# A change to a kernel

A Trainium2 kernel in raw Bass for eight cores. Each change is traced through the code before it is run; then its result is given, and at the end why.

## The inputs

From the reference program:

~~~python
kernel_name = 'mk_audio_tower_d1_tok_audfeat512_r4_e449c4'
~~~

The reference program's inputs, by name, type and shape, before any split over the cores:

~~~text
x: float32 [128, 125, 40]
L0_tok_W: float32 [128, 200]
L0_tok_b: float32 [128]
L0_tok_gamma: float32 [128]
L0_tok_beta: float32 [128]
L0_attn_W_dq: float32 [128, 64]
L0_attn_W_uq: float32 [64, 128]
L0_attn_W_qr: float32 [64, 16]
L0_attn_W_dkv: float32 [128, 85]
L0_attn_W_ukv: float32 [85, 256]
L0_attn_W_kr: float32 [128, 16]
L0_attn_W_o: float32 [128, 128]
L0_attn_q_ln_g: float32 [64]
L0_attn_q_ln_b: float32 [64]
L0_attn_kv_ln_g: float32 [85]
L0_attn_kv_ln_b: float32 [85]
L0_ffn_gate_Wk: float32 [128, 128]
L0_ffn_gate_bk: float32 [128]
L0_ffn_expert_queries: float32 [8, 128]
L0_ffn_Wqkv: float32 [8, 384, 128]
L0_ffn_bqkv: float32 [8, 384]
L0_ffn_Wo: float32 [8, 128, 128]
L0_ffn_bo: float32 [8, 128]
L0_ffn_g1: float32 [8, 128]
L0_ffn_be1: float32 [8, 128]
L0_ffn_W1: float32 [8, 512, 128]
L0_ffn_bf1: float32 [8, 512]
L0_ffn_W2: float32 [8, 128, 512]
L0_ffn_bf2: float32 [8, 128]
L0_ffn_g2: float32 [8, 128]
L0_ffn_be2: float32 [8, 128]
~~~

## The kernel

This version passes the check below. Parts that the changes do not touch are left out, as marked.

~~~python
from contextlib import ExitStack
import concourse.bass as bass
import concourse.mybir as mybir
import numpy as np
ALU = mybir.AluOpType
ACT = mybir.ActivationFunctionType
AX = mybir.AxisListType
F32 = mybir.dt.float32
BF16 = mybir.dt.bfloat16
CORES = 8
B, T_IN, D_IN, CTX = 128, 125, 40, 5
B_CORE = B // CORES
T = T_IN - CTX + 1
D = 128
H, DH = 8, 16
G = 4
NQ = B_CORE // G
STAT_GROUPS = B // G
C = G * T
E, F = 8, 512
FC = F // D
QP, KVP = D // 2, 2 * D // 3
# ... lines 23 to 25 left out
PAIRS = ((0, 0), (0, 1), (0, 2), (1, 0), (1, 1), (2, 0))
STACK = len(PAIRS) * DH
STACK_M = STACK + H
# ... lines 29 to 35 left out
HP = 32
HG = 4
UNITS = E + 1
STEPS = UNITS * G
# ... lines 40 to 49 left out
MLA_CONSTS = (
# ... lines 51 to 58 left out
def build_program(nc, args, x_dram, out):
    with ExitStack() as ctx:
        def sb(name, cols, dt=F32):
            return ctx.enter_context(nc.sbuf_tensor(name, [128, cols], dt))
        class Signal:
            all = []
            def __init__(self, name, per_group=1):
                self.sem = ctx.enter_context(nc.semaphore(name))
                self.n = per_group
                Signal.all.append(self)
            def at(self, q, k):
                return q * self.n + (self.n + k)
        log_sums, recip = sb("log_sums", 2 * T), sb("recip", 2 * T)
        const = {name: recip if name == "causal" else sb(name, n) for name, n in CONSTS}
        c_ = const
        ident, tri, rope_tab = const["ident"], const["tri"], const["rope_tab"]
        col = {n: const["cols"][:, i:i + 1] for i, n in enumerate(COLS)}
        ident_b = sb("ident_b", D, BF16)
        causal_b = sb("causal_b", 2 * T, BF16)
        minus_half = sb("minus_half", 2 * G)
        x1T = sb("x1T", E * C)
        x_slot = [x1T[0:X_ROWS, i * X_COLS:(i + 1) * X_COLS] for i in range(X_SLOTS)]
        bn = sb("bn", 8)
        h_tok, x_tok, z_tok, s_tok, xbo = (sb(n, G * D) for n in ("h_tok", "x_tok", "z_tok", "s_tok", "xbo"))
        h1_tok, acc = sb("h1_tok", G * D), sb("acc", G * D)
        x0T, xT = sb("x0T", C), sb("xT", C)
        y2, yT = sb("y2", C), [sb("yT0", C), sb("yT1", C)]
        z_cat = sb("z_cat", G * CAT)
        q_part, k_part = ([[sb(f"{n}{i}{j}", C, BF16) for j in range(3)] for i in range(2)]
                          for n in ("q_part", "k_part"))
        q_left, k_left = sb("q_left", C), sb("k_left", C)
        q_stack, k_stack = ([sb(f"{n}{i}", H * C, BF16) for i in range(2)] for n in ("q_stack", "k_stack"))
        rotary, rotary_left = sb("rotary", C), sb("rotary_left", C)
        r_part = [sb(f"r_part{j}", C, BF16) for j in range(3)]
        conv_stats = q_left[:, 0:STAT_GROUPS * 6]
# ... lines 94 to 100 stand in the diff
        a_st6, a_mv, a_veps, a_rstd = (
            sb(n, 2 * G * k) for n, k in (("a_st6", 6), ("a_mv", 2), ("a_veps", 1), ("a_rstd", 1)))
        g_max, g_sum, g_rec = sb("g_max", G), sb("g_sum", G), sb("g_rec", G)
        g_d, g_e, g_p, g_rank, g_mask = (sb(n, G * E) for n in ("g_d", "g_e", "g_p", "g_rank", "g_mask"))
        gated, rg = sb("gated", G * E), sb("rg", G)
        own_relu = [sb(f"own_relu{i}", C) for i in range(NQ)]
        other_relu = [h1T[:, i * C:(i + 1) * C] for i in range(SETS)]
        expert_ctx = [h1T[:, 0:C], h1T[:, C:2 * C]]
        mla_ctx = sb("mla_ctx", C)
# ... lines 110 to 115 left out
        psum = ctx.enter_context(nc.psum_tensor("psum", [128, 8, 512], F32))
        def signals(names, per_group=1):
            return [Signal(n, per_group) for n in names.split()]
        (conv_consts, mla_consts, expert_consts, ffn_consts, zeroed, setup_dve,
         setup_pe, setup_rs, bias_done, half_done, half_sent, unit_rows) = (
            ctx.enter_context(nc.semaphore(n))
            for n in ("conv_consts", "mla_consts", "expert_consts", "ffn_consts", "zeroed", "setup_dve", "setup_pe",
                      "setup_rs", "bias_done", "half_done", "half_sent", "unit_rows"))
        s_conv, s_relu, s_bnst = ([Signal(f"{n}{i}") for i in range(SETS)] for n in ("s_conv", "s_relu", "s_bnst"))
        s_x = [Signal(f"s_x{i}", 16) for i in range(X_SLOTS)]
        rotary_in = Signal("rotary_in", 2 * 16 * len(PAIRS))
        (hbn_done, h_out, hbnT_done, z0_done, z0T_done, x0T_done,
         catT_done,
         catT_out, mla_v, rope_proj, rope_mul, rotary_done, r_top, r_rest, r_mid, r_low,
         h1_done, z1_done, z1T_done, xT_done) = signals(
# ... lines 131 to 133 left out
        a_stats, a_aggr, a_veps_done, a_rstd_done = signals("a_stats a_aggr a_veps_done a_rstd_done", 4)
        cat_done, zcat_done = signals("cat_done zcat_done", 2)
        (keys_done, keys_out, gscore_done, gd_done, ge_done, gated_done, gTT_done, gT_done, be2_done,
         acc_init) = signals("keys_done keys_out gscore_done gd_done ge_done gated_done gTT_done gT_done be2_done acc_init")
        gchain = Signal("gchain", 13)
        v_proj = Signal("v_proj", E)
        q_proj, k_proj, v_out, wo_done = signals("q_proj k_proj v_out wo_done", UNITS)
        q_top, q_rest, q_mid, q_low = signals("q_top q_rest q_mid q_low", UNITS)
        k_top, k_rest, k_mid, k_low = signals("k_top k_rest k_mid k_low", UNITS)
        stacking = 16 * len(PAIRS)
        q_in, k_in = ([Signal(f"{n}0", stacking * (1 + E // 2)), Signal(f"{n}1", stacking * (E // 2))]
                      for n in ("q_in", "k_in"))
# ... lines 146 to 153 stand in the diff
        (down_done, gelu2_done, y_done, yT_done, stats2_done, aggr2_done, veps2_done, rstd2_done, rg_done, w_done,
         acc_done) = signals("down_done gelu2_done y_done yT_done stats2_done aggr2_done veps2_done rstd2_done "
                             "rg_done w_done acc_done", E)
        out_sent = Signal("out_sent", 16)
# ... lines 158 to 161 left out
        def bank(i, parts=128, cols=C):
            return psum[0:parts, i, 0:cols]
        def bank_tok(i, b):
            return psum[0:T, i, b * D:(b + 1) * D]
# ... lines 166 to 170 left out
        def parity(unit):
            return 0 if unit == 0 else (unit - 1) % 2
        def stack_count(unit):
            return stacking * (1 if unit == 0 else (unit - 1) // 2 + 1 + (1 - parity(unit)))
        def head(stack, h, b, rows):
            return stack[0:rows, h * C + b * T:h * C + (b + 1) * T]
        def qk_bias(unit, side):
            return col["zero"] if unit == 0 else ecol(("bq", "bk")[side], unit - 1)
        def rows_of(unit, with_max):
            return STACK_R if unit == 0 else STACK_M if with_max else STACK
        def steps_before(unit):
            return {0: -G, 1: G, 2: 0}.get(unit, (unit - 1) * G)
        def step_list(q, ahead):
            steps = [(q, e + 1, b, (e + 1) * G + b) for e in range(E) for b in range(G)]
# ... lines 185 to 192 left out
        def rest(eng, q, unit, side):
            top_, done, parts, left = ((q_top, q_rest, q_part, q_left), (k_top, k_rest, k_part, k_left))[side]
            eng.wait_ge(top_.sem, top_.at(q, unit + 1))
            eng.tensor_tensor(left[:, :], left[:, :], parts[parity(unit)][0][:, :],
                               ALU.subtract).then_inc(done.sem, 1)
        def low(eng, q, unit, side):
            mid_, done, parts, left = ((q_mid, q_low, q_part, q_left), (k_mid, k_low, k_part, k_left))[side]
            eng.wait_ge(mid_.sem, mid_.at(q, unit + 1))
            par = parity(unit)
            eng.tensor_tensor(parts[par][2][:, :], left[:, :], parts[par][1][:, :],
                               ALU.subtract).then_inc(done.sem, 1)
# ... lines 204 to 207 left out
        def _(sp):
            def load_consts(names, sem):
                for name, _ in names:
                    sp.dma_start(const[name][:, :], args[name]).then_inc(sem, 16)
            for i in range(STAT_GROUPS // X_GROUPS):
                if i >= X_SLOTS:
                    last = (i - X_SLOTS + 1) * X_GROUPS - 1
                    sp.wait_ge(s_conv[last % SETS].sem, s_conv[last % SETS].at(last // SETS, 1))
                sp.dma_start(x_slot[i % X_SLOTS], x_dram[:, i * X_COLS:(i + 1) * X_COLS]).then_inc(s_x[i % X_SLOTS].sem, 16)
                if i >= X_SLOTS - 1:
                    load_consts(MLA_CONSTS[i - X_SLOTS + 1:i - X_SLOTS + 2], mla_consts)
            load_consts(MLA_CONSTS[i - X_SLOTS + 2:], mla_consts)
            load_consts(EXPERT_CONSTS, expert_consts)
            load_consts(FFN_CONSTS, ffn_consts)
            def stack_up(q, unit):
# ... lines 223 to 228 stand in the diff
                    for side, parts, stack, ready, arrived in sides:
                        sp.wait_ge(ready[part].sem, ready[part].at(q, unit + 1))
                        sp.nop(nofuse=True)
                        for i, pair in enumerate(PAIRS):
                            if pair[side] == part:
                                sp.dma_start(stack[par][i:STACK:len(PAIRS), :],
                                             parts[par][part][:, :]).then_inc(arrived[par].sem, 16)
            def stack_rotary(n):
                sp.wait_ge(b_done.sem, b_done.at(n, -STEPS + G))
                sp.nop(nofuse=True)
                for part, ready in enumerate((r_top, r_mid, r_low)):
                    sp.wait_ge(ready.sem, ready.at(n, 1))
                    sp.nop(nofuse=True)
                    for side, stack in enumerate((q_stack[0], k_stack[0])):
                        for i, pair in enumerate(PAIRS):
                            if pair[side] == part:
                                sp.dma_start(stack[STACK_M + i:STACK_R:len(PAIRS), :],
                                             r_part[part][side * HP:side * HP + ROPE, :]).then_inc(rotary_in.sem, 16)
            def send(q, lo, hi, sem):
                sp.dma_start(out[q * G + lo:q * G + hi, :, :].rearrange("g t d -> t g d"),
# ... lines 249 to 254 left out
            def turn(q, ahead):
# ... lines 256 to 261 left out
                if ahead:
                    sp.wait_ge(acc_done.sem, acc_done.at(q, E))
                    send(q, 0, G, out_sent.sem)
                else:
                    sp.wait_ge(half_done, 1)
                    send(q, 0, G // 2, half_sent)
                    sp.wait_ge(acc_done.sem, acc_done.at(q, E))
                    send(q, G // 2, G, out_sent.sem)
            all_turns(sp, first, turn)
            sp.wait_ge(half_sent, 16)
            sp.wait_ge(out_sent.sem, out_sent.at(NQ - 1, 16))
        @block.tensor
        def _(pe):
            def conv(g):
                x = x_slot[g // X_GROUPS % X_SLOTS].rearrange("p (s t) -> p s t", t=X_SEQ)
                first_seq, shift = g % X_GROUPS * G, 0
                for j, n in enumerate(SHIFTS):
                    m = pe.matmul(bank(g % SETS), c_["conv_w"][0:n * D_IN, j * D:(j + 1) * D],
# ... lines 280 to 291 left out
            pe.wait_ge(mla_consts, 16 * len(MLA_CONSTS))
            def value_bias():
                for e in range(E):
                    m = pe.matmul(psum[:, 2 + e // 4, (e % 4) * D:(e % 4 + 1) * D], ecol("bv", e).to_broadcast([128, 128]),
                                  wslice("wo", e), start=True, stop=True)
                m.then_inc(setup_pe, 1)
            def score_max(q, unit, b, step):
                par, mla, n = parity(unit), unit == 0, rows_of(unit, False)
                if b == 0:
                    pe.wait_ge(q_in[par].sem, q_in[par].at(q, stack_count(unit)))
# ... lines 302 to 320 stand in the diff
                    at = psum[0:T, 2 + half, 0:C]
                    pe.wait_ge(freed.sem, freed.at(q, step))
                    for h in range(HG):
                        m = pe.matmul(at[:, h * T:(h + 1) * T], head(k_stack[par], half * HG + h, b, n),
                                      head(q_stack[par], half * HG + h, b, n), start=h == 0, stop=True,
                                      skip_group_check=True)
                    if mla:
                        m = pe.matmul(at, ident_b[0:T, 0:T],
# ... lines 329 to 334 stand in the diff
                    pe.wait_ge(v_out.sem, v_out.at(q, unit + 1))
                pe.wait_ge(exp_done.sem, exp_done.at(q, step + 1))
                if b % 2 == 0:
                    pe.wait_ge(norm_done.sem, norm_done.at(q, step // 2))
                pe.nop(nofuse=True)
                for part in range(2):
                    for g in range(2):
                        for j in range(H // 2):
                            h = 2 * j + g
                            at = (b * H + h) * HP - g * DH
                            of = v_one[par][0:T, at:at + HP] if part == 0 else ones[0:T, (1 - g) * DH:(1 - g) * DH + HP]
                            col_at = (2 * part + b % 2) * T
                            m = pe.matmul(psum[HP * j:HP * (j + 1), 7, col_at:col_at + T], of,
                                          probs[b % 2][0:T, h * T:(h + 1) * T], start=g == 0, stop=g == 1,
                                          skip_group_check=True)
# ... lines 350 to 355 left out
            def to_feature(src, i, signal, parts=D, base=0, width=D):
                for b in range(G):
                    m = pe.transpose(psum[0:parts, i, b * T:(b + 1) * T],
# ... lines 359 to 365 left out
            def project(w, src, i, signal, k=D, m=D, off=0):
                ins = pe.matmul(bank(i, m), w[0:k, off:off + m], src[0:k, :], start=True, stop=True)
                if signal is not None:
                    ins.then_inc(signal.sem, 1)
# ... lines 370 to 394 left out
            def a_rope(n):
                pe.wait_ge(catT_out.sem, catT_out.at(n, 1))
                pe.nop(nofuse=True)
                for k, src, rows in ((0, cqT, QP), (1, x0T, D)):
                    for i in range(2):
                        m = pe.matmul(psum[HP * k:HP * (k + 1), 6 - 2 * i, 0:C],
                                      c_["mla_rope"][0:rows, (2 * k + i) * HP:(2 * k + i + 1) * HP], src[0:rows, :],
                                      start=True, stop=True, skip_group_check=True)
                m.then_inc(rope_proj.sem, 1)
            def a_q(n, i):
                project(c_["mla_uq"], cqT, i, q_proj, k=QP)
            def a_k(n, i):
                project(c_["mla_uk"], ckvT, i, k_proj, k=KVP)
            def a_v(n):
                pe.wait_ge(q_top.sem, q_top.at(n, 1))
                for b in range(G):
                    m = pe.matmul(bank_tok(4, b), seq(ckvT, b, KVP), c_["mla_uv"][0:KVP, :], start=True, stop=True)
# ... lines 412 to 415 left out
            def first():
# ... lines 417 to 424 left out
                a_rope(0)
                pe.wait_ge(rotary_done.sem, rotary_done.at(0, 1))
# ... lines 427 to 437 stand in the diff
                        weigh(0, 0, b - 1, b - 1)
                weigh(0, 0, G - 1, G - 1)
# ... lines 440 to 445 left out
                proj_v(0, 0, 5)
                proj_q(0, 1, 4)
# ... lines 448 to 453 stand in the diff
            def turn(q, ahead):
                n = q + 1
                steps = step_list(q, ahead)
                def more(e, b):
# ... lines 458 to 471 left out
                    if e == 0:
                        if b == 0:
                            pe.wait_ge(w_done.sem, w_done.at(q, 0))
                            project(c_["gate_w"], xT, 6, keys_done)
                        if b == 1:
                            pe.wait_ge(keys_out.sem, keys_out.at(q, 1))
                            for i in range(G):
                                m = pe.matmul(psum[0:T, 6, i * E:(i + 1) * E], seq(keysT, i), c_["gate_q"][:, :],
# ... lines 480 to 520 left out
                    if ahead:
# ... lines 522 to 533 left out
                                (a_catT if e == 4 else a_rope)(n)
                        if (e, b) == (E - 1, 1):
# ... lines 536 to 542 stand in the diff
                        pe.wait_ge(w_done.sem, w_done.at(q, -1))
                    if i:
                        weigh(*steps[i - 1])
                    more(unit - 1 if unit else E, b)
                weigh(*steps[-1])
# ... lines 548 to 562 left out
                def behind(e):
# ... lines 564 to 577 left out
                    elif e == 6:
                        proj_k(n, 1, i)
# ... lines 580 to 586 stand in the diff
                for c in range(FC):
                    up(0, c)
# ... lines 589 to 591 left out
                for e in range(E):
                    for c in range(FC):
# ... lines 594 to 599 left out
                            m.then_inc(down_done.sem, 1)
                        if e + 1 < E:
# ... lines 602 to 611 stand in the diff
            all_turns(pe, first, turn)
        @block.scalar
        def _(act):
# ... lines 615 to 617 left out
            for name, _ in CONV_CONSTS:
                act.dma_start(const[name][:, :], args[name]).then_inc(conv_consts, 16)
            act.wait_ge(conv_consts, 16 * len(CONV_CONSTS))
            for g in range(STAT_GROUPS):
                i, p = divmod(g, SETS)
                act.wait_ge(s_conv[p].sem, s_conv[p].at(i, 1))
# ... lines 624 to 629 stand in the diff
                    act.wait_ge(ready.sem, ready.at(q, step + 1))
                    act.activation(probs[b % 2][0:T, half * C:(half + 1) * C], psum[0:T, 2 + half, 0:C], ACT.Exp,
                                   scale=MLA_SCALE if unit == 0 else EXP_SCALE).then_inc(done.sem, 1)
            def reciprocals(q, unit, b, step):
                if b % 2 == 0:
                    return
                pair = step // 2
                act.wait_ge(av_done.sem, av_done.at(q, step + 1))
                act.wait_ge(rec_done.sem, rec_done.at(q, pair))
                act.activation(log_sums[:, :], psum[:, 7, 2 * T:4 * T], ACT.Ln).then_inc(log_done.sem, 1)
# ... lines 640 to 642 left out
            def top(q, unit, side, i):
                par = parity(unit)
                proj, done, parts, left, low, arrived = ((q_proj, q_top, q_part, q_left, q_low, q_in),
                                                         (k_proj, k_top, k_part, k_left, k_low, k_in))[side]
                act.wait_ge(proj.sem, proj.at(q, unit + 1))
                act.wait_ge(low.sem, low.at(q, unit))
                act.activation(left[:, :], bank(i), ACT.Identity, bias=qk_bias(unit, side))
                act.wait_ge(arrived[par].sem, arrived[par].at(q, stack_count(unit) - stacking))
                act.activation(parts[par][0][:, :], bank(i), ACT.Identity,
                               bias=qk_bias(unit, side)).then_inc(done.sem, 1)
            def mid(q, unit, side):
                rest, done, parts, left = ((q_rest, q_mid, q_part, q_left), (k_rest, k_mid, k_part, k_left))[side]
                act.wait_ge(rest.sem, rest.at(q, unit + 1))
                act.activation(parts[parity(unit)][1][:, :], left[:, :], ACT.Copy).then_inc(done.sem, 1)
            def r_tops(n):
                act.wait_ge(rotary_done.sem, rotary_done.at(n, 1))
                act.wait_ge(rotary_in.sem, rotary_in.at(n, 0))
                act.activation(r_part[0][0:2 * HP, :], rotary[0:2 * HP, :], ACT.Copy).then_inc(r_top.sem, 1)
            def r_mids(n):
                act.wait_ge(r_rest.sem, r_rest.at(n, 1))
                act.activation(r_part[1][0:2 * HP, :], rotary_left[0:2 * HP, :], ACT.Copy).then_inc(r_mid.sem, 1)
            def v_copy(par, i):
                act.activation(v_one[par][0:T, :].rearrange("p (c x) -> p c x", x=HP)[:, :, 0:DH],
                               psum[0:T, i, :].rearrange("p (c x) -> p c x", x=DH), ACT.Copy).then_inc(v_out.sem, 1)
# ... lines 667 to 670 left out
            def a_h_tok(n):
                act.wait_ge(hbnT_done.sem, hbnT_done.at(n, 1))
                act.activation(h_tok[0:T, :], psum[0:T, 6, :], ACT.Copy).then_inc(h_out.sem, 1)
            def a_x0T(n):
                act.wait_ge(z0T_done.sem, z0T_done.at(n, 1))
                act.activation(x0T[:, :], bank(6), ACT.Copy).then_inc(x0T_done.sem, 1)
            def a_latents(n):
                act.wait_ge(catT_done.sem, catT_done.at(n, 1))
                act.activation(cqT[0:QP, :], bank(6, QP), ACT.Identity, bias=col["q_b"][0:QP], scale=col["q_g"][0:QP])
# ... lines 680 to 685 left out
            def a_xT_out(n, i):
                act.wait_ge(z1T_done.sem, z1T_done.at(n, 1))
                act.activation(xT[:, :], bank(i), ACT.Copy).then_inc(xT_done.sem, 1)
            def first():
# ... lines 690 to 692 left out
                act.wait_ge(mla_consts, 16 * len(MLA_CONSTS))
# ... lines 694 to 697 left out
                top(0, 0, 0, 5)
                top(0, 0, 1, 7)
                mid(0, 0, 0)
                mid(0, 0, 1)
# ... lines 702 to 708 stand in the diff
                reciprocals(0, 0, G - 1, G - 1)
                a_xT_out(0, 5)
                top(0, 1, 0, 6)
                top(0, 1, 1, 7)
                v_evac(0, 0, 5)
                mid(0, 1, 0)
                mid(0, 1, 1)
                top(0, 2, 0, 4)
# ... lines 717 to 722 stand in the diff
                def x1_out(e):
                    act.wait_ge(zsT_done.sem, zsT_done.at(q, e + 1))
                    act.activation(x1T[:, e * C:(e + 1) * C], bank(5), ACT.Identity, bias=ecol("be1", e),
                                   scale=ecol("g1", e)).then_inc(x1T_done.sem, 1)
                def more_mids(e, b):
                    after = (q, e + 3) if e + 2 < E else (n, 0)
                    if (e + 2 < E or ahead and e + 2 == E) and b in (1, 2):
                        mid(*after, b - 1)
# ... lines 731 to 739 stand in the diff
                        act.wait_ge(keys_done.sem, keys_done.at(q, 1))
                        act.activation(keysT[:, :], bank(6), ACT.Identity, bias=col["gate_b"]).then_inc(keys_out.sem, 1)
# ... lines 742 to 744 left out
                    if (e, b) == (6, 2):
                        act.wait_ge(gTT_done.sem, gTT_done.at(q, 1))
                        act.activation(gT[0:E, :], bank(4, E), ACT.Copy).then_inc(gT_done.sem, 1)
# ... lines 748 to 754 left out
                        r_mids(n)
                    if ahead and (e, b) == (E - 1, 1):
# ... lines 757 to 762 stand in the diff
                    if i:
                        reciprocals(*steps[i - 1])
# ... lines 765 to 767 left out
                reciprocals(*steps[-1])
# ... lines 769 to 778 left out
                for e in range(E):
# ... lines 780 to 789 left out
                    if ahead:
                        i = 7 - e % 2
                        if e == 2:
                            a_xT_out(n, i)
                        if 3 <= e < 7:
# ... lines 795 to 800 stand in the diff
            for t_ in v_one:
                dve.memset(t_[:, :], 0.0)
            for t_ in neg_max:
# ... lines 804 to 811 left out
            dve.wait_ge(mla_consts, 16 * len(MLA_CONSTS))
            dve.tensor_copy(ident_b[:, :], ident[:, :])
# ... lines 814 to 826 left out
            def norm_stats(q, k, sources, tiles, sigs):
# ... lines 828 to 830 left out
                for i, src in enumerate(sources):
                    ins = dve.bn_stats(t_st[0:T, 6 * i:6 * i + 6], src)
                ins.then_inc(s_stats.sem, 1)
                dve.wait_ge(s_stats.sem, s_stats.at(q, k))
                dve.nop(nofuse=True)
                for i in range(m):
                    ins = dve.bn_aggr(t_mv[0:T, 2 * i:2 * i + 2], t_st[0:T, 6 * i:6 * i + 6])
                ins.then_inc(s_aggr.sem, 1)
# ... lines 839 to 841 left out
            def standardize(pairs, t_mv, t_rstd):
                for i, (dst, src) in enumerate(pairs):
                    ins = dve.tensor_scalar(dst, src, t_mv[0:T, 2 * i:2 * i + 1], t_rstd[0:T, i:i + 1],
                                            ALU.subtract, ALU.mult)
                return ins
            ahead_tiles, ahead_sigs = (a_st6, a_mv, a_veps), (a_stats, a_aggr, a_veps_done, a_rstd_done)
            tiles = (st6, mv, veps)
# ... lines 849 to 871 stand in the diff
                dst = mla_ctx if unit == 0 else expert_ctx[(unit - 1) % 2]
                dve.wait_ge(rec_done.sem, rec_done.at(q, step // 2 + 1))
                if unit >= 3:
                    dve.wait_ge(wo_done.sem, wo_done.at(q, unit - 1))
                dve.tensor_tensor(dst[:, (b - 1) * T:(b + 1) * T], psum[:, 7, 0:2 * T], recip[:, :],
# ... lines 877 to 886 left out
            def cat_pairs(half, i):
                return [(z_cat[0:T, (2 * half + k) * CAT + o:(2 * half + k) * CAT + o + w],
                         psum[0:T, i, k * CAT + o:k * CAT + o + w])
                        for k in range(2) for o, w in ((0, QP), (QP, KVP))]
            def half_of(tile, half):
                n = tile.shape[1] // 2
                return tile[:, half * n:(half + 1) * n]
            def a_norm1(n, half, i):
                dve.wait_ge(cat_done.sem, cat_done.at(n, half + 1))
                norm_stats(n, 2 + half, [p[1] for p in cat_pairs(half, i)], [half_of(t_, half) for t_ in ahead_tiles],
                           ahead_sigs)
            def a_norm1_out(n, half, i):
                dve.wait_ge(a_rstd_done.sem, a_rstd_done.at(n, 2 + half))
                standardize(cat_pairs(half, i), half_of(a_mv, half), half_of(a_rstd, half)).then_inc(zcat_done.sem, 1)
# ... lines 901 to 909 left out
            def a_r_rest(n):
                dve.wait_ge(r_top.sem, r_top.at(n, 1))
                dve.wait_ge(r_low.sem, r_low.at(n, 0))
                dve.tensor_tensor(rotary_left[0:2 * HP, :], rotary[0:2 * HP, :], r_part[0][0:2 * HP, :],
                                  ALU.subtract).then_inc(r_rest.sem, 1)
            def a_norm2(n, i):
                dve.wait_ge(wo_done.sem, wo_done.at(n, 1))
                dve.tensor_tensor(h1_tok[0:T, :], psum[0:T, i, :], h_tok[0:T, :], ALU.add).then_inc(h1_done.sem, 1)
# ... lines 918 to 922 left out
            def first():
# ... lines 924 to 930 left out
                rest(dve, 0, 0, 1)
                low(dve, 0, 0, 1)
# ... lines 933 to 935 left out
                for i in range(2):
                    half = const["bo_rows"][:, i * 4 * D:(i + 1) * 4 * D]
                    m = dve.tensor_tensor(half, psum[:, 2 + i, :], half, ALU.add)
# ... lines 939 to 952 stand in the diff
                for unit in (1, 2):
                    rest(dve, 0, unit, 1)
# ... lines 955 to 963 stand in the diff
                count = [0]
                def link(ins):
                    count[0] += 1
                    ins.then_inc(gchain.sem, 1)
# ... lines 968 to 970 left out
                per_tok = lambda t_: t_[0:T, :].rearrange("p (b o) -> p b o", o=1).to_broadcast([T, G, E])
                def gate_scores():
                    dve.wait_ge(gscore_done.sem, gscore_done.at(q, 1))
                    sc = psum[0:T, 6, 0:G * E].rearrange("p (b e) -> p b e", b=G)
# ... lines 975 to 981 left out
                def gate_rank():
                    p_j = g_p[0:T, :].rearrange("p (b o j) -> p b o j", b=G, o=1).to_broadcast([T, G, E, E])
                    p_e = g_p[0:T, :].rearrange("p (b e o) -> p b e o", b=G, o=1).to_broadcast([T, G, E, E])
# ... lines 985 to 988 left out
                    lower = tri[0:T, :].rearrange("p (o e j) -> p o e j", o=1, e=E).to_broadcast([T, G, E, E])
# ... lines 990 to 1000 left out
                def residual(e):
                    dve.wait_ge(wo_done.sem, wo_done.at(q, e + 2))
                    dve.wait_ge(xbo_done.sem, xbo_done.at(q, e + 1))
                    dve.tensor_tensor(s_tok[0:T, :], psum[0:T, 6, :], xbo[0:T, :], ALU.add).then_inc(res_done.sem, 1)
# ... lines 1005 to 1010 left out
                    dve.wait_ge(zsT_done.sem, zsT_done.at(q, e))
                    standardize([(tok(z_tok, b), tok(s_tok, b)) for b in range(G)], mv, rstd).then_inc(zs_done.sem, 1)
# ... lines 1013 to 1021 stand in the diff
                        a_r_rest(n)
# ... lines 1023 to 1030 left out
                    if (e, b) == (7, 0):
                        dve.wait_ge(be2_done.sem, be2_done.at(q, 1))
                        dve.wait_ge(out_sent.sem, out_sent.at(q, 0))
                        dve.tensor_tensor(acc[0:T, :], psum[0:T, 6, :], h1_tok[0:T, :],
# ... lines 1035 to 1046 left out
                for i, (qq, unit, b, step) in enumerate(steps):
                    if i + 2 < len(steps):
# ... lines 1049 to 1056 stand in the diff
                    residual(E - 1)
                    first_norm(E - 1)
                    first_norm_out(E - 1)
                def second_norm(e):
# ... lines 1061 to 1068 left out
                    for b in range(G):
                        ins = dve.scalar_tensor_tensor(tok(w_tok, b), bank_tok(i, b), mv[0:T, 2 * b:2 * b + 1], g2,
                                                       ALU.subtract, ALU.mult)
                    ins.then_inc(w_done.sem, 1)
                def second_norm_out(e):
# ... lines 1074 to 1076 left out
                    for b in range(G):
                        ins = dve.scalar_tensor_tensor(tok(acc, b), tok(w_tok, b), rg[0:T, b:b + 1], tok(acc, b),
                                                       ALU.mult, ALU.add)
                        if q == NQ - 1 and e == E - 1 and b == G // 2 - 1:
                            ins.then_inc(half_done, 1)
                    ins.then_inc(acc_done.sem, 1)
                for e in range(E):
                    if ahead and e == 1:
                        a_norm2(n, 7)
                    if e:
# ... lines 1087 to 1092 stand in the diff
                    dve.tensor_tensor(yT[e % 2][:, :], y2[:, :], x1T[:, e * C:(e + 1) * C],
                                      ALU.add).then_inc(y_done.sem, 1)
                    if ahead and e == 1:
                        a_norm2_out(n)
# ... lines 1097 to 1109 stand in the diff
        def _(pool):
            for signal in Signal.all:
                pool.nop(nofuse=True).then_inc(signal.sem, signal.n)
            pool.wait_ge(mla_consts, 16 * len(MLA_CONSTS))
            for i, stack in enumerate(k_stack):
                pool.tensor_copy(stack[STACK:STACK_M, :].rearrange("p (h c) -> p h c", h=H),
# ... lines 1116 to 1123 stand in the diff
            def power(q, k, m, src, dst, veps_sig, rstd_sig):
# ... lines 1125 to 1130 stand in the diff
            def r_lows(n):
                pool.wait_ge(r_mid.sem, r_mid.at(n, 1))
                pool.tensor_tensor(r_part[2][0:2 * HP, :], rotary_left[0:2 * HP, :], r_part[1][0:2 * HP, :],
                                   ALU.subtract).then_inc(r_low.sem, 1)
            def first():
                for k in range(3):
                    ahead_power(0, k)
# ... lines 1138 to 1147 stand in the diff
                def more(e, b):
                    after = (q, e + 3) if e + 2 < E else (n, 0)
# ... lines 1150 to 1176 stand in the diff
                if ahead:
                    ahead_power(n, 3)
# ... lines 1179 to 1184 stand in the diff
            all_turns(pool, first, turn)
def layouts(n):
    f = np.float32
    def rows(*parts, cols):
        out = np.zeros((128, cols), f)
        at = 0
# ... lines 1191 to 1194 left out
    by_dim = np.arange(D).reshape(H, DH).T.ravel()
    by_dim_r = np.arange(ROPE).reshape(H, DR).T.ravel()
    def rotary_cols(w):
        return [np.pad(w[:, i], ((0, 0), (0, HP - ROPE))) for i in (by_dim_r, by_dim_r ^ 1)]
# ... lines 1199 to 1256 left out
~~~

## The check

Each version is built for the chip and then run in the instruction-level simulator with its race detector on. The run must end, and the outputs must be finite and agree with the reference within bounds. A version can fail by a data race, a semaphore race, a deadlock, NaN or inf, wrong values, a read of memory that it has not written, or a refusal by the build. The simulator fills memory that was never written with NaN and refuses most reads of bytes that still belong to an earlier tile.

## Change 1, to the kernel above

~~~diff
--- before.py
+++ after.py
@@ -94,7 +94,7 @@
         v_one = [sb("v_one0", G * H * HP), sb("v_one1", G * H * HP)]
         probs = [sb("probs0", H * T), sb("probs1", H * T)]
         ones = sb("ones", 3 * DH)
-        neg_max = [sb("neg_max0", HP, BF16), sb("neg_max1", HP, BF16)]
+        neg_max = [sb("neg_max0", D, BF16), sb("neg_max1", D, BF16)]
         neg_max_t = [sb("neg_max_t0", D, BF16), sb("neg_max_t1", D, BF16)]
         h1T = sb("h1T", FC * C)
         st6, mv, veps, rstd = sb("st6", G * 6), sb("mv", G * 2), sb("veps", G), sb("rstd", G)
@@ -146,8 +146,8 @@
         a_done, max_done, b_done, exp_done, av_done = signals("a_done max_done b_done exp_done av_done", STEPS)
         log_done, rec_done, norm_done = signals("log_done rec_done norm_done", STEPS // 2)
         b_half, exp_half = signals("b_half exp_half", STEPS)
-        max_turned, max_rows = signals("max_turned max_rows", STEPS)
-        rows_clear = Signal("rows_clear")
+        max_turned, max_out, max_rows = signals("max_turned max_out max_rows", STEPS)
+        rows_clear = Signal("rows_clear", 32)
         (xbo_done, res_done, stats_done, aggr_done, veps_done, rstd_done, zs_done, zsT_done, x1T_done) = signals(
             "xbo_done res_done stats_done aggr_done veps_done rstd_done zs_done zsT_done x1T_done", E)
         up_done, gelu1_done = signals("up_done gelu1_done", E * FC)
@@ -223,6 +223,13 @@
                 par = parity(unit)
                 sp.wait_ge(b_done.sem, b_done.at(q, steps_before(unit)))
                 sp.nop(nofuse=True)
+                if unit == 0:
+                    if q == 0:
+                        sp.wait_ge(mla_consts, 16 * len(MLA_CONSTS))
+                        sp.nop(nofuse=True)
+                    for i in range(2):
+                        sp.dma_start(q_stack[0].bitcast(F32)[STACK + i * HG:STACK + (i + 1) * HG, :],
+                                     c_["mla_uq"][QP:D, 0:T]).then_inc(rows_clear.sem, 16)
                 sides = ((0, q_part, q_stack, (q_top, q_mid, q_low), q_in),
                          (1, k_part, k_stack, (k_top, k_mid, k_low), k_in))
                 for part in range(3):
@@ -302,19 +309,25 @@
                     pe.wait_ge(k_in[par].sem, k_in[par].at(q, stack_count(unit)))
                     if mla:
                         pe.wait_ge(rotary_in.sem, rotary_in.at(q, rotary_in.n))
-                        pe.wait_ge(rows_clear.sem, rows_clear.at(q, 1))
+                        pe.wait_ge(rows_clear.sem, rows_clear.at(q, 32))
                 pe.wait_ge(max_done.sem, max_done.at(q, step))
-                for h in range(H):
-                    m = pe.matmul(psum[0:T, h // HG, (h % HG) * T:(h % HG + 1) * T], head(q_stack[par], h, b, n),
-                                  head(k_stack[par], h, b, n), start=h % HG == 0 or not mla, stop=True,
-                                  skip_group_check=True)
-                if mla:
-                    for half in range(2):
+                for half in (1, 0):
+                    if half == 0:
+                        pe.wait_ge(max_out.sem, max_out.at(q, step))
+                    for h in range(half * HG, (half + 1) * HG):
+                        m = pe.matmul(psum[0:T, half, (h % HG) * T:(h % HG + 1) * T], head(q_stack[par], h, b, n),
+                                      head(k_stack[par], h, b, n), start=h % HG == 0 or not mla, stop=True,
+                                      skip_group_check=True)
+                    if mla:
                         m = pe.matmul(psum[0:T, half, 0:C], ident_b[0:T, 0:T],
                                       causal_b[0:T, 0:T].rearrange("p (o k) -> p o k", o=1).to_broadcast([T, HG, T]),
                                       start=False, stop=True, skip_group_check=True)
                 m.then_inc(a_done.sem, 1)
-            def scores_by_key(q, unit, b, step):
+            def turn_max(q, unit, b, step):
+                pe.wait_ge(max_done.sem, max_done.at(q, step + 1))
+                pe.matmul(psum[:, 0, 0:T], neg_max[b % 2][0:T, :], ident_b[0:T, 0:T], start=True, stop=True,
+                          skip_group_check=True).then_inc(max_turned.sem, 1)
+            def scores_by_key(q, unit, b, step, following=None):
                 par, mla, n = parity(unit), unit == 0, rows_of(unit, True)
                 pe.wait_ge(max_rows.sem, max_rows.at(q, step + 1))
                 for half, (freed, ready) in enumerate(((exp_half, b_half), (exp_done, b_done))):
@@ -329,6 +342,8 @@
                                       causal_b[0:T, T:2 * T].rearrange("p (o k) -> p o k", o=1).to_broadcast([T, HG, T]),
                                       start=False, stop=True, skip_group_check=True)
                     m.then_inc(ready.sem, 1)
+                    if half == 0 and following:
+                        turn_max(*following)
             def weigh(q, unit, b, step):
                 par = parity(unit)
                 if b == 0:
@@ -427,11 +442,12 @@
                 a_v(0)
                 value_bias()
                 score_max(0, 0, 0, 0)
+                turn_max(0, 0, 0, 0)
                 score_max(0, 0, 1, 1)
                 for b in range(G):
                     if b == 0:
                         pe.wait_ge(bias_done, 1)
-                    scores_by_key(0, 0, b, b)
+                    scores_by_key(0, 0, b, b, (0, 0, b + 1, b + 1) if b + 1 < G else None)
                     if b + 2 < G:
                         score_max(0, 0, b + 2, b + 2)
                     if b:
@@ -448,6 +464,7 @@
                 pe.wait_ge(q_top.sem, q_top.at(0, 2))
                 proj_k(0, 1, 6)
                 score_max(0, 1, 0, G)
+                turn_max(0, 1, 0, G)
                 score_max(0, 1, 1, G + 1)
                 pe.wait_ge(q_top.sem, q_top.at(0, 3))
                 pe.wait_ge(k_top.sem, k_top.at(0, 3))
@@ -536,7 +553,7 @@
                             pe.wait_ge(v_out.sem, v_out.at(q, E + 1))
                             a_v(n)
                 for i, (qq, unit, b, step) in enumerate(steps):
-                    scores_by_key(qq, unit, b, step)
+                    scores_by_key(qq, unit, b, step, steps[i + 1] if i + 1 < len(steps) else None)
                     if i + 2 < len(steps):
                         score_max(*steps[i + 2])
                     if i == 1:
@@ -580,7 +597,7 @@
                     elif e == 7:
                         proj_v(n, 0, i)
                 pe.wait_ge(x1T_done.sem, x1T_done.at(q, 1))
-                pe.wait_ge(max_done.sem, max_done.at(n if ahead else q, G if ahead else STEPS))
+                pe.wait_ge(max_out.sem, max_out.at(n if ahead else q, G if ahead else STEPS))
                 pe.wait_ge(exp_done.sem, exp_done.at(n if ahead else q, G if ahead else STEPS))
                 if q == 0:
                     pe.wait_ge(ffn_consts, 16 * len(FFN_CONSTS))
@@ -602,10 +619,12 @@
                             up(e + 1, c)
                         if c == 1 and e:
                             tail(e - 1)
+                        if c == 1 and e == E - 1 and ahead:
+                            score_max(n, 1, 0, G)
                     if ahead:
                         behind(e)
                 if ahead:
-                    score_max(n, 1, 0, G)
+                    turn_max(n, 1, 0, G)
                 tail(E - 1)
                 if ahead:
                     score_max(n, 1, 1, G + 1)
@@ -624,6 +643,11 @@
                 if g >= NQ:
                     act.wait_ge(s_bnst[p].sem, s_bnst[p].at(i, 0))
                 act.activation(relu_tile(g)[:, :], bank(p), ACT.Relu, bias=col["conv_b"]).then_inc(s_relu[p].sem, 1)
+            def max_rows_out(q, unit, b, step):
+                act.wait_ge(max_turned.sem, max_turned.at(q, step + 1))
+                act.wait_ge(max_rows.sem, max_rows.at(q, step - 1))
+                act.activation(neg_max_t[b % 2][STACK:STACK_M, 0:T], psum[STACK:STACK_M, 0, 0:T],
+                               ACT.Copy).then_inc(max_out.sem, 1)
             def exps(q, unit, b, step):
                 act.wait_ge(av_done.sem, av_done.at(q, step - 1))
                 for half, (ready, done) in enumerate(((b_half, exp_half), (b_done, exp_done))):
@@ -702,7 +726,10 @@
                 r_tops(0)
                 r_mids(0)
                 a_v_out(0)
+                max_rows_out(0, 0, 0, 0)
                 for b in range(G):
+                    if b + 1 < G:
+                        max_rows_out(0, 0, b + 1, b + 1)
                     exps(0, 0, b, b)
                     if b:
                         reciprocals(0, 0, b - 1, b - 1)
@@ -717,6 +744,7 @@
                 mid(0, 2, 0)
                 top(0, 2, 1, 6)
                 mid(0, 2, 1)
+                max_rows_out(0, 1, 0, G)
             def turn(q, ahead):
                 n = q + 1
                 steps = step_list(q, ahead)
@@ -731,9 +759,8 @@
                 def more(e, b):
                     after = (q, e + 3) if e + 2 < E else (n, 0)
                     if e + 2 < E or ahead and e + 2 == E:
-                        if b == 0:
-                            top(*after, 0, 4)
-                            top(*after, 1, 5)
+                        if b < 2:
+                            top(*after, b, 4 + b)
                     if b == 1 and e + 1 < E:
                         v_evac(q, e + 1, 4)
                     if (e, b) == (0, 0):
@@ -757,6 +784,8 @@
                         a_v_out(n)
                 exp_log_table()
                 for i, (qq, unit, b, step) in enumerate(steps):
+                    if i + 1 < len(steps):
+                        max_rows_out(*steps[i + 1])
                     exps(qq, unit, b, step)
                     if b == 2:
                         more_mids(unit - 1 if unit else E, b)
@@ -795,6 +824,7 @@
                             top(n, *((1, 0), (1, 1), (2, 0), (2, 1))[e - 3], i)
                         if e == 7:
                             v_evac(n, 0, i)
+                            max_rows_out(n, 1, 0, G)
             all_turns(act, first, turn)
         @block.vector
         def _(dve):
@@ -849,23 +879,9 @@
             def row_max(q, unit, b, step):
                 dve.wait_ge(a_done.sem, a_done.at(q, step + 1))
                 dve.wait_ge(max_turned.sem, max_turned.at(q, step - 1))
-                dve.tensor_reduce(neg_max[b % 2][0:T, 0:H].rearrange("p (a h) -> p a h", a=2),
+                dve.tensor_reduce(neg_max[b % 2][0:T, STACK:STACK_M].rearrange("p (a h) -> p a h", a=2),
                                   psum[0:T, 0:2, 0:C].rearrange("p a (h k) -> p a h k", h=HG),
                                   AX.X, ALU.max, negate=True).then_inc(max_done.sem, 1)
-            def max_out(q, unit, b, step):
-                dve.wait_ge(max_done.sem, max_done.at(q, step + 1))
-                dve.wait_ge(max_rows.sem, max_rows.at(q, step - 1))
-                for i in range(D // HP):
-                    ins = dve.transpose(neg_max_t[b % 2][STACK:128, i * HP:(i + 1) * HP],
-                                        neg_max[b % 2][i * HP:(i + 1) * HP, :])
-                ins.then_inc(max_turned.sem, 1)
-                dve.wait_ge(max_turned.sem, max_turned.at(q, step + 1))
-                if unit == 0 and b == 0:
-                    dve.wait_ge(rows_clear.sem, rows_clear.at(q, 1))
-                rows = q_stack[parity(unit)][STACK:STACK_M, :].rearrange("p (h c) -> p h c", h=H)
-                dve.tensor_copy(rows[:, :, b * T:(b + 1) * T],
-                                neg_max_t[b % 2][STACK:STACK_M, 0:T].rearrange("p (o t) -> p o t", o=1).to_broadcast(
-                                    [H, H, T])).then_inc(max_rows.sem, 1)
             def norm_ctx(q, unit, b, step):
                 if b % 2 == 0:
                     return
@@ -939,14 +955,11 @@
                 m.then_inc(bias_done, 1)
                 for b in range(2):
                     row_max(0, 0, b, b)
-                    max_out(0, 0, b, b)
                 for b in range(G):
                     if b + 2 < G:
                         row_max(0, 0, b + 2, b + 2)
                     if b:
                         norm_ctx(0, 0, b - 1, b - 1)
-                    if b + 2 < G:
-                        max_out(0, 0, b + 2, b + 2)
                 norm_ctx(0, 0, G - 1, G - 1)
                 a_norm2(0, 6)
                 a_norm2_out(0)
@@ -955,9 +968,7 @@
                     low(dve, 0, unit, 1)
                     if unit == 1:
                         row_max(0, 1, 0, G)
-                        max_out(0, 1, 0, G)
                 row_max(0, 1, 1, G + 1)
-                max_out(0, 1, 1, G + 1)
             def turn(q, ahead):
                 n = q + 1
                 steps = step_list(q, ahead)
@@ -1013,9 +1024,6 @@
                 def more(e, b):
                     if ahead and (e, b) == (0, 0):
                         a_hbn(n)
-                    if ahead and (e, b) == (7, 0):
-                        dve.wait_ge(b_done.sem, b_done.at(q, E * G))
-                        dve.memset(q_stack[0][STACK:STACK_M, :], 0.0).then_inc(rows_clear.sem, 1)
                     if ahead and (e, b) in ((3, 0), (4, 0)):
                         a_norm1_out(n, e - 3, 6)
                     if ahead and (e, b) == (6, 0):
@@ -1049,8 +1057,6 @@
                         row_max(*steps[i + 2])
                     if i:
                         norm_ctx(*steps[i - 1])
-                    if i + 2 < len(steps):
-                        max_out(*steps[i + 2])
                     more(unit - 1 if unit else E, b)
                 norm_ctx(*steps[-1])
                 if not ahead:
@@ -1087,6 +1093,8 @@
                         second_norm(e - 1)
                     if 0 < e < E - 1:
                         second_norm_out(e - 1)
+                    if ahead and e == E - 1:
+                        row_max(n, 1, 0, G)
                     dve.wait_ge(gelu2_done.sem, gelu2_done.at(q, e + 1))
                     if e:
                         dve.wait_ge(yT_done.sem, yT_done.at(q, e - 1))
@@ -1097,13 +1105,10 @@
                 if not ahead:
                     second_norm_out(E - 2)
                 if ahead:
-                    row_max(n, 1, 0, G)
-                    max_out(n, 1, 0, G)
                     second_norm_out(E - 2)
                 second_norm(E - 1)
                 if ahead:
                     row_max(n, 1, 1, G + 1)
-                    max_out(n, 1, 1, G + 1)
                 second_norm_out(E - 1)
             all_turns(dve, first, turn)
         @block.gpsimd
@@ -1116,8 +1121,6 @@
                                  ident[STACK:STACK_M, STACK:STACK_M].rearrange("p (h o) -> p h o", o=1).to_broadcast(
                                      [H, H, C])).then_inc(unit_rows, 1)
                 pool.wait_ge(unit_rows, i + 1)
-            pool.memset(q_stack[0][STACK:STACK_M, :], 0.0).then_inc(rows_clear.sem, 1)
-            pool.wait_ge(rows_clear.sem, rows_clear.at(0, 1))
             pool.wait_ge(zeroed, 1)
             pool.wait_ge(setup_dve, 2)
             pool.tensor_tensor(bn[:, 3:4], bn[:, 2:3], minus_half[:, 0:1], ALU.pow).then_inc(setup_rs, 1)
@@ -1125,6 +1128,16 @@
                 pool.wait_ge(veps_sig.sem, veps_sig.at(q, k))
                 pool.tensor_tensor(dst[0:T, 0:m], src[0:T, 0:m], minus_half[0:T, 0:m],
                                    ALU.pow).then_inc(rstd_sig.sem, 1)
+            def spread_max(q, unit, b, step):
+                pool.wait_ge(max_out.sem, max_out.at(q, step + 1))
+                if unit == 0 and b == 0:
+                    pool.wait_ge(rows_clear.sem, rows_clear.at(q, 32))
+                rows = q_stack[parity(unit)][STACK:STACK_M, :].rearrange("p (h c) -> p h c", h=H)
+                pool.drain()
+                pool.tensor_copy(rows[:, :, b * T:(b + 1) * T],
+                                 neg_max_t[b % 2][STACK:STACK_M, 0:T].rearrange("p (o t) -> p o t", o=1).to_broadcast(
+                                     [H, H, T])).then_inc(max_rows.sem, 1)
+                pool.wait_ge(max_rows.sem, max_rows.at(q, step + 1))
             def ahead_power(n, k):
                 at = G if k == 2 else 0
                 power(n, k + 1, G, a_veps[:, at:at + G], a_rstd[:, at:at + G], a_veps_done, a_rstd_done)
@@ -1138,10 +1151,13 @@
                 rest(pool, 0, 0, 0)
                 low(pool, 0, 0, 0)
                 r_lows(0)
+                for b in range(G):
+                    spread_max(0, 0, b, b)
                 ahead_power(0, 3)
                 for unit in (1, 2):
                     rest(pool, 0, unit, 0)
                     low(pool, 0, unit, 0)
+                spread_max(0, 1, 0, G)
             def turn(q, ahead):
                 n = q + 1
                 steps = step_list(q, ahead)
@@ -1150,27 +1166,28 @@
                     split = e + 2 < E or ahead and e + 2 == E
                     if ahead and (e, b) == (6, 0):
                         r_lows(n)
-                    if split and b == 0:
-                        rest(pool, *after, 0)
-                        rest(pool, *after, 1)
                     if e > 0 and b == 1:
                         power(q, e, G, veps, rstd, veps_done, rstd_done)
-                    if split and b == 1:
-                        low(pool, *after, 0)
-                    if split and b == 2:
-                        low(pool, *after, 1)
+                    if split and b < 2:
+                        rest(pool, *after, b)
+                    if split and b > 1:
+                        low(pool, *after, b - 2)
                     if e < E and b == 2:
                         if e == 0:
                             pool.wait_ge(z1_done.sem, z1_done.at(q, 1))
                         if e == 0 and q == 0:
                             pool.wait_ge(bias_done, 1)
                         pool.wait_ge(res_done.sem, res_done.at(q, e))
-                        for i in range(G):
+                    if e < E and b > 1:
+                        for i in range(2 * b - 4, 2 * b - 2):
                             ins = pool.tensor_tensor(tok(xbo, i), tok(x_tok, i), wslice("bo_rows", e)[0:T], ALU.add)
+                    if e < E and b == 3:
                         ins.then_inc(xbo_done.sem, 1)
                     if ahead and (e, b) in ((0, 3), (2, 3), (3, 3)):
                         ahead_power(n, {0: 0, 2: 1, 3: 2}[e])
-                for _, unit, b, _ in steps:
+                for i, (_, unit, b, _) in enumerate(steps):
+                    if i + 1 < len(steps):
+                        spread_max(*steps[i + 1])
                     more(unit - 1 if unit else E, b)
                 if not ahead:
                     more(E, 1)
@@ -1179,6 +1196,8 @@
                 for e in range(E):
                     if ahead and e > 2 and e < 7:
                         rest(pool, n, *((1, 0), (1, 1), (2, 0), (2, 1))[e - 3])
+                    if ahead and e == E - 1:
+                        spread_max(n, 1, 0, G)
                     power(q, e + 1, G, veps, rstd, veps2_done, rstd2_done)
                     if ahead and e > 2 and e < 7:
                         low(pool, n, *((1, 0), (1, 1), (2, 0), (2, 1))[e - 3])
~~~

### Trace

1. Hunks in order.
- `neg_max` widens from 32 to 128 bf16 columns (192 bytes more each).
- Signal `max_out` is added; `rows_clear` goes to 32 per group.
- SP gains two DMAs into `q_stack[0]` rows 96..103, from `mla_uq`.
- `score_max` runs half 1 (bank 1), then half 0 (bank 0) behind `max_out`.
- `turn_max` is new on PE (bank 0), threaded through `scores_by_key`, `first`, `turn` and the FFN tail.
- The wait before `up` moves from `max_done` to `max_out`; `score_max(n,1,0,G)` moves into FFN e=7, c=1.
- Scalar gains `max_rows_out`; the k-side `top` moves to b=1.
- Vector loses `max_out()` and the clearing memset; `row_max` writes columns 96..103.
- Pool loses its memset, gains `spread_max`, and redistributes `rest`, `low` and the `xbo` adds.

2. Shapes. T=121, C=484, STACK=16*6=96, STACK_M=104. `q_stack[0]` is 3872 bf16, or 1936 F32. Each clear writes 4*1936=7744 elements; the source `[64:128, 0:121]` has 64*121=7744. Both sides are F32, so SP needs no cast, and SBUF to SBUF on SP is allowed. Each partition is reached through dim 0. Are the source values zero? `project(c_["mla_uq"], cqT, i, q_proj, k=QP)` uses rows 0..63 only, and `rows` in `layouts` starts from `np.zeros((128, cols), f)`. The line that builds `mla_uq` is left out. SP waits for `mla_consts` first, so the bytes are loaded. Whether the handle accepts `bitcast` rests on the builder.

3. Count of `rows_clear`. The Pool nop adds 32 and each turn's DMAs add 2*16. `at(0,32)=64` is the nop plus both DMAs; `at(1,32)=96`, and at q=3 it is 160. Only full totals are waited for, so no partial DMA count satisfies the wait.

4. Can a later clear overtake a reader of the rows? `stack_up(n,0)` waits `b_done.at(n,-4)`, equal to `b_done.at(q,32)`: steps 0..31 are finished. Unit 7 (steps 28..31) is the last parity-0 unit; unit 8 uses `q_stack[1]`. Pool's unit-7 spreads precede those `b_done` values, since `scores_by_key` waits on `max_rows`. Closed.

5. Is `turn_max` arithmetic and legal? lhsT is `neg_max[0:121, 0:128]` bf16, rhs `ident_b` 121 by 121, out `psum[:,0,0:121]` fp32, inside one bank. Output partition 96+j carries head j's negated maximum, matching `(a h)` with a=2, h=4. bf16 values pass an identity product exactly. Scalar copies partitions 96..103 to SBUF bf16, and Pool copies SBUF to SBUF, so Pool never touches PSUM. The 120 other columns of `neg_max` come from the memset in `for t_ in neg_max`, whose body is left out; the old transpose read all 128 rows and the full old width. An unwritten column would affect other output partitions only, but could still be refused as a read. The visible sibling uses `t_[:, :]`.

6. Bank 0. Score half 0 of step s is read by `row_max(s)`; `turn_max(s)` waits `max_done.at(q,s+1)`; Scalar reads after `max_turned`; `score_max(s+1)` half 0 waits `max_out.at(q,s+1)`. Half 1 may overlap the Scalar read, but it is bank 1, and `max_done.at(q,s+1)` has freed that. `a_done` now sits on half 0's last matmul; the Trainium skill states MATMULs complete in program order (TensorE page), so it covers half 1. No collision pair remains.

7. Two-slot buffers. `row_max(s)` waits `max_turned.at(q,s-1)`, so turn s-2 has read `neg_max[b%2]`. `max_rows_out(s)` waits `max_rows.at(q,s-1)`, so spread s-2 has read `neg_max_t[b%2]`. Spread 4 rewrites b=0 columns of `q_stack[0]`, last read by `scores_by_key` step 0, which precedes `turn_max(4)` on PE. For unit 0, the zeros of column block b are replaced only after `score_max(b)`, through the `max_done` chain.

8. First trips in `first`. PE: score 0, turn 0, score 1, key 0 half 0, turn 1, key 0 half 1, score 2, key 1 with turn 2, score 3, weigh 0. Scalar: out 0, out 1, exp 0, out 2, exp 1, out 3, exp 2. Out 1 needs turn 1, which needs key 0 half 0, which needs spread 0, which needs out 0. Out 2 needs turn 2 inside key 1, whose half 0 needs exp 0, earlier on Scalar. Out 3 needs turn 3 in key 2; its half 0 needs exp 1, also earlier. Last: key 3 needs spread 3 from out 3. Acyclic.

9. Steps 4 and 5. PE runs `proj_q(0,1,4)` and `proj_k(0,1,6)` before score 4. Scalar reaches out 4 after `mid(0,2,1)`, needing Vector's `rest` for unit 2, which follows `row_max` 4. That needs score 4 only. Score 5 then waits out 4. No cycle.

10. Middle trip, s=17 (unit 4, b=1). PE key 17 needs spread 17, from Pool's previous trip; turn 18 needs `row_max` 18, from Vector's previous trip; score 19 needs out 18, first in Scalar's trip 17. So PE's trip 17 waits for Scalar's `more` of trip 16. The visible `top` there needs lows and arrivals from earlier trips. Does moving k `top` to b=1 expose bank 5? From b=2, PE's `more` follows score half 0, which waits for a Scalar output issued after `more(e,1)`, so k `top` has already been issued. PE's own `k_top` waits in `more` are left out.

11. Pool redistribution. b=0 and 1: `rest` sides 0, 1; b=2 and 3: `low` sides 0, 1. Scalar's `mid` side 0 comes at b=1 and side 1 at b=2, each one trip after its `rest`. `power` now precedes the side-1 `rest`; its Vector producer is partly left out. The visible chain gives Vector no need for that `mid`. `xbo` indices are 0,1 at b=2 and 2,3 at b=3, with the increment on the last. `residual(e)` needs the b=3 context, normalised in the next unit's b=0 trip, so delivery is in time. The removed Vector memset went with its old `rows_clear` wait; Pool now carries that wait, as does PE.

12. FFN boundary. At e=7, c=1 no further `up` is issued; banks 0 and 1 are free if `up` uses bank c and the down projection waits for gelu c, lines left out. Vector runs `second_norm(6)`, then `row_max` 4. PE then does c=2,3, `behind(7)`, turn, `tail(7)`. Scalar's output follows `v_evac`; Pool's spread precedes power 8, whose producer needs `tail(7)`. None of the spread's predecessors needs power 8. Then score 5 waits out 4 and Vector's `row_max` 5 follows. Closed on the printed order.

13. Weighing. No printed line yields a race or cycle. The riskiest new access is the bank-0 turn beside scores; `pe.wait_ge(max_out.sem, max_out.at(q, step))` closes it. Residual risks are the bank of `up`, hidden `k_top` waits, and the builder's view of the bitcast. The forecast is a pass.

Verdict before the run: it passes the check (chance of passing: 80 in 100).

### Result

The version passed the check. It also gave the right result on a Trainium2 chip.

## Why change 1 passed

A near version failed with a data race:

~~~text
RaceCondition: Serialization hazard (Pool instruction with Q7 core 6 reading SBUF partitions 96-111 then Pool instruction with Q7 core 0 reading SBUF partitions 96-111): the earlier instruction is Pool instruction #23 and engine Pool is only synchronized with Pool instructions through #22 when the current instruction issues; two Q7 cores both reading, or both writing, the same 16 SBUF partitions at the same time can corrupt data and hang the Pool engine (seen on trn2 hardware). Make the Pool engine wait for the earlier instruction's completion before it issues the current one.
Earlier instruction:
[cut]
~~~

From that version to this one:

~~~diff
--- before.py
+++ after.py
@@ -1134,7 +1134,9 @@
                     pool.wait_ge(rows_clear.sem, rows_clear.at(q, 32))
                 rows = q_stack[parity(unit)][STACK:STACK_M, :].rearrange("p (h c) -> p h c", h=H)
+                pool.drain()
                 pool.tensor_copy(rows[:, :, b * T:(b + 1) * T],
                                  neg_max_t[b % 2][STACK:STACK_M, 0:T].rearrange("p (o t) -> p o t", o=1).to_broadcast(
                                      [H, H, T])).then_inc(max_rows.sem, 1)
+                pool.wait_ge(max_rows.sem, max_rows.at(q, step + 1))
             def ahead_power(n, k):
                 at = G if k == 2 else 0
~~~

The easiest break is the new Pool work in `spread_max`. Its `pool.tensor_copy` starts at partition 96, so Q7 core 0 serves 96-111. In a Pool instruction that starts at partition 0, core 6 serves them. The Trainium skill's GPSIMD page says consecutive Pool instructions are no barrier between Q7 cores. The message supplies the rule that decides the case: two cores both reading, or both writing, the same 16 partitions can corrupt data and hang the engine.

The near version differs only in lacking `pool.drain()` and the closing `pool.wait_ge(max_rows.sem, max_rows.at(q, step + 1))`. Its message has core 6 reading, then core 0 reading, with Pool synchronized only through #22. The pair is likely `low(pool, 0, 2, 0)` and `spread_max(0, 1, 0, G)` in `first`: `max_out` for step 4 does not depend on that `low`. For step 0 the `q_low`, `q_in`, `a_done`, `max_out` chain already orders the unit-0 `low`.

The drain closes this direction; the PSUM page says a drain waits until the engine is idle. The closing wait covers the reverse one, the copy followed by a full-height `rest` or other Pool operation; that direction alone was not run. The setup copies, which also start at partition 96, keep `pool.wait_ge(unit_rows, i + 1)`.

The trace in hindsight. The forecast was right. Steps 6 to 9 soundly close bank 0, the two-slot buffers and the opening cycles. The trace missed the decisive risk: it never quotes `pool.drain()` or the wait after the copy, and never compares the Q7 cores of Pool neighbours. Step 11 treats Pool order only as a matter of delivery, and step 13 ranks the bank-0 turn as riskiest.

The build and run settle that the `bitcast` is accepted and that no unwritten `neg_max` read is refused. They also settle, for this program in the check, the bank of `up` and the cycles. Steps 2, 5, 10, 11 and 12 rested partly on left-out lines.

To carry over. When a change adds a Pool compute instruction whose operands start at a partition other than 0, map its Q7 cores from that start and compare them with the Pool instructions before and after.
